# Software-pipelined LayerNorm, dilated block-max attention and FFN kernel: hi/lo float32r products and hand-placed semaphores on five engines

A Trainium2 kernel in raw Bass, reviewed for correctness before it was run.

## The reference

~~~python
import numpy as np
import jax
import jax.numpy as jnp
def _softmax(x, axis=-1):
    return jax.nn.softmax(x, axis=axis)
def _gelu(x):
    return jax.nn.gelu(x, approximate=True)
def _silu(x):
    return jax.nn.silu(x)
def _sigmoid(x):
    return jax.nn.sigmoid(x)
def _layernorm(x, axis=-1, eps=1e-05):
    m = jnp.mean(x, axis=axis, keepdims=True)
    v = jnp.var(x, axis=axis, keepdims=True)
    return (x - m) / jnp.sqrt(v + eps)
def _scatter_add(tgt, idx, src, axis=0):
    return tgt.at[idx].add(src)
def _segment_sum(src, seg, n):
    return jax.ops.segment_sum(src, seg, n)
kernel_name = 'mk_prb_d1_jaxref_r4_0bb327'
def setup_inputs(seed: int=0):
    np.random.seed(seed)
    _w = jnp.asarray
    def _L0_attn_setup():
        import jax, jax.numpy as jnp
        import numpy as np
        H = 16
        SEG = 512
        DIL = 8
        BLOCK_M = 64
        key = jax.random.key(seed)
        k1, k2, k3 = jax.random.split(key, 3)
        B, M, D = (2, 2048, 256)
        x = jax.random.normal(k1, (B, M, D), dtype=jnp.float32)
        Wqkv = jax.random.normal(k2, (3 * D, D), dtype=jnp.float32) * 0.02
        Wout = jax.random.normal(k3, (D, D), dtype=jnp.float32) * 0.02
        return {'x': x, 'Wqkv': Wqkv, 'Wout': Wout}
    _L0_attn_in = _L0_attn_setup()
    def _L0_ffn_setup():
        import jax, jax.numpy as jnp
        import numpy as np
        HIDDEN = 256
        INTER = 1024
        key = jax.random.key(seed)
        k1, k2, k3, k4, k5 = jax.random.split(key, 5)
        hidden_states = jax.random.normal(k1, (4, 512, HIDDEN), dtype=jnp.float32)
        W1 = jax.random.normal(k2, (HIDDEN, INTER), dtype=jnp.float32) * (1.0 / np.sqrt(HIDDEN))
        b1 = jax.random.normal(k3, (INTER,), dtype=jnp.float32) * 0.02
        W2 = jax.random.normal(k4, (INTER, HIDDEN), dtype=jnp.float32) * (1.0 / np.sqrt(INTER))
        b2 = jax.random.normal(k5, (HIDDEN,), dtype=jnp.float32) * 0.02
        return {'hidden_states': hidden_states, 'W1': W1, 'b1': b1, 'W2': W2, 'b2': b2}
    _L0_ffn_in = _L0_ffn_setup()
    _d = {'L0_attn_x': _L0_attn_in['x'], 'L0_attn_Wqkv': _L0_attn_in['Wqkv'], 'L0_attn_Wout': _L0_attn_in['Wout'], 'L0_ffn_W1': _L0_ffn_in['W1'], 'L0_ffn_b1': _L0_ffn_in['b1'], 'L0_ffn_W2': _L0_ffn_in['W2'], 'L0_ffn_b2': _L0_ffn_in['b2']}
    _x0 = _d['L0_attn_x']
    _d['L0_attn_x'] = jax.random.normal(jax.random.fold_in(jax.random.key(seed), 1), (16, 1024, 256), dtype=_x0.dtype)
    del _x0
    return _d
def reference(L0_attn_x, L0_attn_Wqkv, L0_attn_Wout, L0_ffn_W1, L0_ffn_b1, L0_ffn_W2, L0_ffn_b2):
    def _L0_attn_ref(x, Wqkv, Wout):
        import jax, jax.numpy as jnp
        import numpy as np
        H = 16
        SEG = 512
        DIL = 8
        BLOCK_M = 64
        B, M, D = x.shape
        hd = D // H
        scale = hd ** (-0.5)
        S = M // SEG
        Kn = SEG // DIL
        nb = SEG // BLOCK_M
        qkv = jnp.einsum('bmd,ed->bme', x, Wqkv).reshape(B, M, 3, H, hd)
        qkv = jnp.transpose(qkv, (2, 0, 3, 1, 4))
        q, k, v = (qkv[0] * scale, qkv[1], qkv[2])
        q4 = q.reshape(B, H, S, SEG, hd)
        k4 = k.reshape(B, H, S, SEG, hd)[:, :, :, ::DIL]
        v4 = v.reshape(B, H, S, SEG, hd)[:, :, :, ::DIL]
        scores = jnp.einsum('bhspd,bhskd->bhspk', q4, k4)
        scores = scores.reshape(B, H, S, nb, BLOCK_M, Kn)
        c = jnp.max(scores, axis=4, keepdims=True)
        w = jnp.exp(scores - c)
        den = jnp.sum(w, axis=-1) + 1e-10
        num = jnp.einsum('bhsnmk,bhskd->bhsnmd', w, v4)
        out = num / den[..., None]
        out = out.reshape(B, H, M, hd)
        out = jnp.transpose(out, (0, 2, 1, 3)).reshape(B, M, D)
        return jnp.einsum('bmd,ed->bme', out, Wout)
    def _L0_ffn_ref(hidden_states, W1, b1, W2, b2):
        import jax, jax.numpy as jnp
        import numpy as np
        HIDDEN = 256
        INTER = 1024
        h = jax.nn.relu(jnp.einsum('bsh,hi->bsi', hidden_states, W1) + b1)
        return jnp.einsum('bsi,ih->bsh', h, W2) + b2
    x = L0_attn_x
    xn = _layernorm(x, axis=-1)
    x = x + _L0_attn_ref(xn, L0_attn_Wqkv, L0_attn_Wout) + _L0_ffn_ref(xn, L0_ffn_W1, L0_ffn_b1, L0_ffn_W2, L0_ffn_b2)
    return x
_drawn_inputs = setup_inputs
def setup_inputs(seed=0):
    import zlib
    import numpy as np
    out = dict(_drawn_inputs(seed))
    spreads = {}
    factors = {'L0_attn_Wqkv': 5.357, 'L0_attn_Wout': 5.332, 'L0_ffn_b1': 4.93, 'L0_ffn_b2': 3.541}
    for name, (base, spread) in spreads.items():
        noise = np.random.default_rng([zlib.crc32(name.encode()), seed]).standard_normal(out[name].shape)
        drawn = base * np.exp(spread * noise) if base else spread * noise
        out[name] = jnp.asarray(drawn.astype(out[name].dtype))
    for name, factor in factors.items():
        out[name] = (out[name] * factor).astype(out[name].dtype)
    return out
~~~

## The kernel

A first version; none has passed the check yet.

The kernel computes `x + attention(LN(x)) + FFN(LN(x))` over 32 segments of 512 tokens. Each step normalises and projects segment `s+2`, runs attention for `s+1`, and runs the FFN and output projection for `s`. Most matrix products use float32r operands split into a rounded part and a residual. Scores pack the four hi/lo combinations of 32 channels into one 128-row contraction. All eight PSUM banks are shared through counted semaphores, and a runtime loop covers the steady state.

~~~python
from contextlib import ExitStack
import concourse.bass as bass
from concourse import mybir
F32 = mybir.dt.float32
F32R = mybir.dt.float32r
ALU = mybir.AluOpType
ACT = mybir.ActivationFunctionType
AX = mybir.AxisListType
P = 128
H = 16
HD = 16
SEG = 512
DIL = 8
BLOCK_M = 64
KEYS = SEG // DIL
T = SEG // P
NB = SEG // BLOCK_M
PB = P // NB
PAIRS = H // 2
QUADS = 2
D = H * HD
DH = D // P
EPS = 1e-5
GUARD = 1e-10
def ln_attention_ffn(nc, x, wq_t, wkv_t, wout_t, w1, b1, w2, b2, out):
    NSEG = x.shape[0] * x.shape[1] // SEG
    INTER = w1.shape[1]
    NH = INTER // P
    SCALE = float(HD) ** -0.5
    HBUF = 4
    LAG = 2
    YB = 2
    PAIR_ORDER = [half * (PAIRS // 2) + j for j in range(PAIRS // 2) for half in range(DH)]
    PACKED = 16 * 8
    assert D == 256 and x.shape[2] == D and NSEG % 2 == 0 and NH == PAIRS and 2 * KEYS == P
    assert T == 4 and PB * NB == P
    x_rows = x.rearrange("b (s p t) d -> (b s) p t d", p=P, t=T)
    out_rows = out.rearrange("b (s p t) d -> (b s) p t d", p=P, t=T)
    with ExitStack() as ctx:
        def sb(name, shape, dt):
            return ctx.enter_context(nc.sbuf_tensor(name, shape, dt))
        def sem(name):
            return ctx.enter_context(nc.semaphore(name))
        identity = sb("identity", [P, P], F32)
        kv_mask = sb("kv_mask", [P, 2 * D], F32)
        head_ones = sb("head_ones", [P, 2 * HD], F32)
        minus_half = sb("minus_half", [P, T], F32)
        b1_cols = sb("b1_cols", [P, NH], F32)
        b2_rows = sb("b2_rows", [P, D], F32)
        wq = [sb(f"wq_{n}", [P, DH, D], F32R) for n in ("hi", "lo")]
        wkv = [sb(f"wkv_{n}", [P, DH, 2 * D], F32R) for n in ("hi", "lo")]
        wout = [sb(f"wout_{n}", [P, DH, D], F32R) for n in ("hi", "lo")]
        w1s = [sb(f"w1_{n}", [P, DH, INTER], F32R) for n in ("hi", "lo")]
        w2s = [sb(f"w2_{n}", [P, NH, D], F32R) for n in ("hi", "lo")]
        x_raw = sb("x_raw", [P, 2, T, D], F32)
        x_b2 = sb("x_b2", [P, 2, T, D], F32)
        stats = sb("stats", [P, T, 6], F32)
        mean_var = sb("mean_var", [P, T, 2], F32)
        var_eps = sb("var_eps", [P, T], F32)
        rstd = sb("rstd", [P, T], F32)
        xn = sb("xn", [P, T, D], F32)
        xt = [sb(f"xt_{n}", [P, 2, DH, SEG], F32R) for n in ("hi", "lo")]
        xkey = [sb(f"xkey_{n}", [P, DH, P], F32R) for n in ("hi", "lo")]
        q_part = [sb(f"q_{n}", [P, DH, SEG], F32R) for n in ("hi", "lo")]
        q_pack = sb("q_pack", [P, PAIRS, SEG], F32R)
        kv = sb("kv", [P, 2, 2 * D], F32)
        k_part = [sb(f"k_{n}", [P, DH, P], F32R) for n in ("hi", "lo")]
        k_pack = sb("k_pack", [P, PAIRS, P], F32R)
        s_max = sb("s_max", [P, PAIRS, NB], F32)
        w_exp = sb("w_exp", [P, PAIRS, SEG], F32)
        num = sb("num", [P, QUADS, SEG], F32)
        den = sb("den", [P, QUADS, SEG], F32)
        att = sb("att", [P, QUADS, SEG], F32)
        att_part = [sb(f"att_{n}", [P, 2, QUADS, SEG], F32R) for n in ("hi", "lo")]
        h_full = sb("h_full", [P, HBUF, SEG], F32)
        h_part = [sb(f"h_{n}", [P, HBUF, SEG], F32R) for n in ("hi", "lo")]
        y = sb("y", [P, 2, T, D], F32)
        w1_raw = w_exp[:].rearrange("p a b -> p (a b)")[:, 0:DH * INTER].rearrange("p (c n) -> p c n", c=DH)
        w2_raw = w_exp[:].rearrange("p a b -> p (a b)")[:, DH * INTER:].rearrange("p (c n) -> p c n", c=NH)
        wkv_raw = y[:].rearrange("p a b c -> p (a b c)")[:, 0:2 * DH * D].rearrange("p (c n) -> p c n", c=DH)
        wq_raw = y[:].rearrange("p a b c -> p (a b c)")[:, 2 * DH * D:3 * DH * D].rearrange("p (c n) -> p c n", c=DH)
        wout_raw = y[:].rearrange("p a b c -> p (a b c)")[:, 3 * DH * D:].rearrange("p (c n) -> p c n", c=DH)
        def bank(name):
            return ctx.enter_context(nc.psum_tensor(name, [P, SEG], F32))
        misc = [bank(f"misc{i}") for i in range(2)]
        h_bank = [bank(f"h_bank{i}") for i in range(2)]
        s_bank = [bank(f"s_bank{i}") for i in range(2)]
        y_bank = [bank(f"y_bank{i}") for i in range(YB)]
        const_loaded = sem("const_loaded")
        wqkv_loaded = sem("wqkv_loaded")
        w1_loaded = sem("w1_loaded")
        w2_loaded = sem("w2_loaded")
        identity_zero = sem("identity_zero")
        consts_made = sem("consts_made")
        masks_zero = sem("masks_zero")
        masks_made = sem("masks_made")
        w_hi = sem("w_hi")
        w_lo = sem("w_lo")
        x_loaded = [sem(f"x_loaded{i}") for i in range(2)]
        x_b2_ready = sem("x_b2_ready")
        stats_part = sem("stats_part")
        stats_ready = sem("stats_ready")
        var_ready = sem("var_ready")
        rstd_ready = sem("rstd_ready")
        xn_ready = sem("xn_ready")
        xt_psum = sem("xt_psum")
        xt_hi = sem("xt_hi")
        xt_lo = sem("xt_lo")
        xkey_hi = sem("xkey_hi")
        xkey_lo = sem("xkey_lo")
        q_psum = sem("q_psum")
        q_hi = sem("q_hi")
        q_lo = sem("q_lo")
        pair_packed = [sem(f"pair_packed{j}") for j in range(PAIRS // 2)]
        kv_psum = sem("kv_psum")
        kv_ready = sem("kv_ready")
        kt_psum = sem("kt_psum")
        k_hi = sem("k_hi")
        k_lo = sem("k_lo")
        s_psum = sem("s_psum")
        max_ready = sem("max_ready")
        s_shifted = sem("s_shifted")
        w_ready = sem("w_ready")
        pv_psum = sem("pv_psum")
        num_ready = sem("num_ready")
        den_ready = sem("den_ready")
        rden_ready = sem("rden_ready")
        att_ready = sem("att_ready")
        att_hi = sem("att_hi")
        att_lo = sem("att_lo")
        h_psum = sem("h_psum")
        h_ready = sem("h_ready")
        h_hi = sem("h_hi")
        h_lo = sem("h_lo")
        h_used = sem("h_used")
        y_psum = sem("y_psum")
        y_ready = sem("y_ready")
        y_stored = [sem(f"y_stored{i}") for i in range(2)]
        def wait(eng, s, value):
            if not isinstance(value, int) or value > 0:
                eng.wait_ge(s, value)
        def iterations(eng, step):
            step(-2, 0, False, False, True)
            step(-1, 1, False, True, True)
            step(0, 0, True, True, True)
            step(1, 1, True, True, True)
            with eng.Fori(1, NSEG // 2 - 1) as half:
                step(half * 2, 0, True, True, True)
                step(half * 2 + 1, 1, True, True, True)
            step(NSEG - 2, 0, True, True, False)
            step(NSEG - 1, 1, True, False, False)
        splits = [(wkv_raw, wkv, wqkv_loaded, 32), (wq_raw, wq, wqkv_loaded, 32), (w1_raw, w1s, w1_loaded, 16),
                  (w2_raw, w2s, w2_loaded, 32), (wout_raw, wout, w2_loaded, 32)]
        def f32(tile):
            return tile.bitcast(F32)
        block = ctx.enter_context(nc.Block())
        @block.sync
        def _(sp):
            def step(s, par, ffn, attention, norm):
                if norm:
                    wait(sp, x_b2_ready, s + 1)
                    wait(sp, xn_ready, s + 1)
                    sp.dma_start(x_raw[:, par], x_rows[s + 2]).then_inc(x_loaded[par], 16)
                if isinstance(s, int) and s == -2:
                    sp.dma_start(wq_raw, wq_t.rearrange("(c p) n -> p c n", p=P)).then_inc(wqkv_loaded, 16)
                    sp.dma_start(wkv_raw, wkv_t.rearrange("(c p) n -> p c n", p=P)).then_inc(wqkv_loaded, 16)
                    sp.dma_start(w1_raw, w1.rearrange("(c p) n -> p c n", p=P)).then_inc(w1_loaded, 16)
                    sp.dma_start(w2_raw, w2.rearrange("(c p) n -> p c n", p=P)).then_inc(w2_loaded, 16)
                    sp.dma_start(wout_raw, wout_t.rearrange("(c p) n -> p c n", p=P)).then_inc(w2_loaded, 16)
                    sp.dma_start(b1_cols[:], b1).then_inc(const_loaded, 16)
                    sp.dma_start(b2_rows[:], b2.partition_broadcast(P)).then_inc(const_loaded, 16)
                if norm:
                    wait(sp, s_psum, (s + 2) * PAIRS)
                    wait(sp, k_hi, s + 3)
                    wait(sp, k_lo, s + 3)
                    for j in range(PAIRS // 2):
                        for r, part in enumerate((0, 0, 1, 1)):
                            sp.dma_start(f32(k_pack[32 * r:32 * r + 32, j::PAIRS // 2, :]),
                                         f32(k_part[part][32 * j:32 * j + 32])).then_inc(pair_packed[j], 16)
                    wait(sp, q_hi, (s + 3) * DH)
                    wait(sp, q_lo, (s + 3) * DH)
                    for j in range(PAIRS // 2):
                        for r, part in enumerate((0, 1, 0, 1)):
                            sp.dma_start(f32(q_pack[32 * r:32 * r + 32, j::PAIRS // 2, :]),
                                         f32(q_part[part][32 * j:32 * j + 32])).then_inc(pair_packed[j], 16)
                if ffn:
                    wait(sp, y_ready, (s + 1) * YB)
                    sp.dma_start(out_rows[s], y[:, par]).then_inc(y_stored[par], 16)
            iterations(sp, step)
            for par in range(2):
                sp.wait_ge(y_stored[par], 16 * (NSEG // 2))
        @block.gpsimd
        def _(pool):
            pool.memset(minus_half[:], -0.5).then_inc(consts_made, 1)
            pool.memset(identity[:], 0.0).then_inc(identity_zero, 1)
            pool.wait_ge(identity_zero, 1)
            pool.affine_select(out=identity[:], in_=identity[:], compare_op=ALU.not_equal, fill=1.0,
                               base=0, pattern=[[-1, P]], channel_multiplier=1).then_inc(consts_made, 1)
            def inverse_deviation(s):
                wait(pool, stats_ready, s + 3)
                wait(pool, xn_ready, s + 2)
                pool.tensor_scalar(var_eps[:], mean_var[:, :, 1], EPS, None, ALU.add).then_inc(var_ready, 1)
                wait(pool, var_ready, s + 3)
                wait(pool, consts_made, 2)
                pool.tensor_tensor(rstd[:], var_eps[:], minus_half[:], ALU.pow).then_inc(rstd_ready, 1)
            def hidden_lo(s, i):
                n = s * NH + i
                wait(pool, h_ready, n + 1)
                wait(pool, h_hi, n + 1)
                wait(pool, h_used, n - HBUF + 1)
                pool.tensor_tensor(h_part[1][:, i % HBUF], h_full[:, i % HBUF], f32(h_part[0][:, i % HBUF]),
                                   ALU.subtract).then_inc(h_lo, 1)
            def attention_out(s, quad):
                wait(pool, rden_ready, s * QUADS + quad + 1)
                wait(pool, num_ready, s * QUADS + quad + 1)
                wait(pool, att_hi, (s - 1) * QUADS + quad + 1)
                pool.tensor_tensor(att[:, quad], num[:, quad], den[:, quad], ALU.mult).then_inc(att_ready, 1)
            def attention_lo(s, quad, par):
                wait(pool, att_ready, s * QUADS + quad + 1)
                wait(pool, att_hi, s * QUADS + quad + 1)
                pool.tensor_tensor(att_part[1][:, par, quad], att[:, quad], f32(att_part[0][:, par, quad]),
                                   ALU.subtract).then_inc(att_lo, 1)
            def residual(s, par):
                if isinstance(s, int) and s == -1:
                    pool.wait_ge(const_loaded, 32)
                wait(pool, x_loaded[1 - par], residual_loads(s, par))
                wait(pool, y_ready, s * YB)
                pool.tensor_tensor(x_b2[:, 1 - par], x_raw[:, 1 - par],
                                   b2_rows[:].unsqueeze(1).to_broadcast([P, T, D]), ALU.add).then_inc(x_b2_ready, 1)
            def residual_loads(s, par):
                return (s + 1 - (1 - par)) * 8 + 16
            def step(s, par, ffn, attention, norm):
                for i in range(NH):
                    if ffn:
                        hidden_lo(s, i)
                        if i in (0, 4):
                            attention_out(s, i // 4)
                        if i in (2, 5):
                            attention_lo(s, 0 if i == 2 else 1, par)
                    if i == 2 and norm:
                        inverse_deviation(s)
                    if i == 6 and attention:
                        residual(s, par)
            iterations(pool, step)
        @block.scalar
        def _(act):
            def split_hi(n):
                raw, parts, loaded, count = splits[n]
                act.wait_ge(loaded, count)
                act.copy(parts[0][:], raw).then_inc(w_hi, 1)
            def hidden(s, i):
                n = s * NH + i
                if isinstance(s, int) and s == 0 and i == 0:
                    act.wait_ge(const_loaded, 32)
                wait(act, h_psum, n + 1)
                wait(act, h_lo, n - HBUF + 1)
                wait(act, h_used, n - HBUF + 1)
                act.activation(h_part[0][:, i % HBUF], h_bank[i % 2][:], ACT.Relu,
                               bias=b1_cols[:, i:i + 1]).then_inc(h_hi, 1)
                act.activation(h_full[:, i % HBUF], h_bank[i % 2][:], ACT.Relu,
                               bias=b1_cols[:, i:i + 1]).then_inc(h_ready, 1)
            def exponential(s, n):
                pair = PAIR_ORDER[n]
                wait(act, s_shifted, (s + 1) * PAIRS + n + 1)
                act.activation(w_exp[:, pair], w_exp[:, pair], ACT.Exp).then_inc(w_ready, 1)
            def attention_hi(s, quad, par):
                wait(act, att_ready, s * QUADS + quad + 1)
                wait(act, y_psum, (s - 1) * YB)
                act.copy(att_part[0][:, par, quad], att[:, quad]).then_inc(att_hi, 1)
            def attention_drain(s, quad):
                n = (s + 1) * QUADS + quad + 1
                wait(act, pv_psum, n)
                wait(act, att_ready, n - QUADS)
                act.copy(num[:, quad], misc[0][:]).then_inc(num_ready, 1)
                act.add(den[:, quad], misc[1][:], GUARD).then_inc(den_ready, 1)
            def step(s, par, ffn, attention, norm):
                if isinstance(s, int) and s == -1:
                    for n in range(2, len(splits)):
                        split_hi(n)
                for i in range(NH):
                    if ffn:
                        hidden(s, i)
                        if i in (1, 5):
                            attention_hi(s, i // 4, par)
                    if attention and i >= 1:
                        exponential(s, i - 1)
                if norm:
                    for c in range(DH):
                        wait(act, xt_psum, (s + 2) * DH + c + 1)
                        act.copy(xt[0][:, par, c], misc[c][:]).then_inc(xt_hi, 1)
                        act.copy(xkey[0][:, c].rearrange("p (a k) -> p a k", a=2),
                                 misc[c][:, 0:P:2].unsqueeze(1).to_broadcast([P, 2, KEYS])).then_inc(xkey_hi, 1)
                if attention:
                    exponential(s, PAIRS - 1)
                if norm:
                    wait(act, kt_psum, s + 3)
                    act.copy(k_part[0][:].rearrange("p c k -> p (c k)"), misc[1][:, 0:DH * P]).then_inc(k_hi, 1)
                if attention:
                    attention_drain(s, 0)
                if norm:
                    for m in range(DH):
                        wait(act, q_psum, (s + 2) * DH + m + 1)
                        act.copy(q_part[0][:, m], misc[m][:]).then_inc(q_hi, 1)
                if attention:
                    attention_drain(s, 1)
            for n in range(2):
                split_hi(n)
            iterations(act, step)
        @block.vector
        def _(dve):
            def split_lo(n):
                raw, parts, loaded, count = splits[n]
                dve.wait_ge(loaded, count)
                dve.wait_ge(w_hi, n + 1)
                dve.tensor_tensor(parts[1][:], raw, f32(parts[0][:]), ALU.subtract).then_inc(w_lo, 1)
            dve.memset(kv_mask[:], 0.0).then_inc(masks_zero, 1)
            dve.memset(head_ones[:], 0.0).then_inc(masks_zero, 1)
            dve.wait_ge(masks_zero, 2)
            mask = kv_mask[:].rearrange("p (w a b d) -> p w a b d", w=2, a=PAIRS, b=2)
            for b in range(2):
                rows = slice(b * KEYS, (b + 1) * KEYS)
                dve.memset(mask[rows, 0, :, b, :], SCALE).then_inc(masks_made, 1)
                dve.memset(mask[rows, 1, :, b, :], 1.0).then_inc(masks_made, 1)
                dve.memset(head_ones[rows, b * HD:(b + 1) * HD], 1.0).then_inc(masks_made, 1)
            def statistics(s, par):
                wait(dve, x_loaded[par], (s + 2 - par) * 8 + 16)
                for t in range(T):
                    op = dve.bn_stats(stats[:, t], x_raw[:, par, t])
                op.then_inc(stats_part, 1)
                wait(dve, stats_part, s + 3)
                wait(dve, var_ready, s + 2)
                for t in range(T):
                    op = dve.bn_aggr(mean_var[:, t], stats[:, t])
                op.then_inc(stats_ready, 1)
            def normalise(s, par):
                wait(dve, stats_ready, s + 3)
                wait(dve, rstd_ready, s + 3)
                wait(dve, xt_psum, (s + 2) * DH)
                for t in range(T):
                    op = dve.tensor_scalar(xn[:, t], x_raw[:, par, t], mean_var[:, t, 0:1], rstd[:, t:t + 1],
                                           ALU.subtract, ALU.mult)
                op.then_inc(xn_ready, 1)
            def shift_scores(s, n):
                pair = PAIR_ORDER[n]
                ps = s_bank[n % 2][:].rearrange("p (t n i) -> p t n i", t=T, n=NB)
                wait(dve, s_psum, (s + 1) * PAIRS + n + 1)
                dve.tensor_reduce(s_max[:, pair], ps.rearrange("p t n i -> p n t i"), AX.XY,
                                  ALU.max).then_inc(max_ready, 1)
                if n == 0:
                    wait(dve, pv_psum, (s + 1) * QUADS)
                wait(dve, max_ready, (s + 1) * PAIRS + n + 1)
                top = s_max[:, pair].unsqueeze(1).unsqueeze(3).to_broadcast([P, T, NB, PB])
                dve.tensor_tensor(w_exp[:, pair].rearrange("p (t n i) -> p t n i", t=T, n=NB), ps, top,
                                  ALU.subtract).then_inc(s_shifted, 1)
            def invert_den(s, quad):
                wait(dve, den_ready, s * QUADS + quad + 1)
                dve.reciprocal(den[:, quad], den[:, quad]).then_inc(rden_ready, 1)
            def project_in(s, par):
                for c in range(DH):
                    wait(dve, xt_hi, (s + 2) * DH + c + 1)
                    dve.tensor_tensor(xt[1][:, par, c], misc[c][:], f32(xt[0][:, par, c]),
                                      ALU.subtract).then_inc(xt_lo, 1)
                    wait(dve, xkey_hi, (s + 2) * DH + c + 1)
                    dve.tensor_tensor(xkey[1][:, c].rearrange("p (a k) -> p a k", a=2),
                                      misc[c][:, 0:P:2].unsqueeze(1).to_broadcast([P, 2, KEYS]),
                                      f32(xkey[0][:, c]).rearrange("p (a k) -> p a k", a=2),
                                      ALU.subtract).then_inc(xkey_lo, 1)
                if isinstance(s, int) and s == -2:
                    dve.wait_ge(masks_made, 6)
                wait(dve, kv_psum, s + 3)
                dve.tensor_tensor(kv[:, par], misc[0][:], kv_mask[:], ALU.mult).then_inc(kv_ready, 1)
                wait(dve, kt_psum, s + 3)
                wait(dve, k_hi, s + 3)
                dve.tensor_tensor(k_part[1][:].rearrange("p c k -> p (c k)"), misc[1][:, 0:DH * P],
                                  f32(k_part[0][:]).rearrange("p c k -> p (c k)"), ALU.subtract).then_inc(k_lo, 1)
                for m in range(DH):
                    wait(dve, q_hi, (s + 2) * DH + m + 1)
                    dve.tensor_tensor(q_part[1][:, m], misc[m][:], f32(q_part[0][:, m]),
                                      ALU.subtract).then_inc(q_lo, 1)
            def step(s, par, ffn, attention, norm):
                if isinstance(s, int) and s == -1:
                    for n in range(2, len(splits)):
                        split_lo(n)
                if ffn:
                    invert_den(s, 0)
                if attention:
                    for n in (0, 1):
                        shift_scores(s, n)
                if norm:
                    statistics(s, par)
                if attention:
                    shift_scores(s, 2)
                if ffn:
                    invert_den(s, 1)
                if attention:
                    for n in (3, 4):
                        shift_scores(s, n)
                if norm:
                    normalise(s, par)
                if attention:
                    for n in (5, 6, 7):
                        shift_scores(s, n)
                if norm:
                    project_in(s, par)
                if ffn:
                    wait(dve, x_b2_ready, s + 1)
                    wait(dve, y_stored[par], (s - par) * 8)
                    for b in range(YB):
                        wait(dve, y_psum, s * YB + b + 1)
                        dve.tensor_tensor(y[:, par, 2 * b:2 * b + 2],
                                          y_bank[b][:].rearrange("p (t d) -> p t d", t=2),
                                          x_b2[:, par, 2 * b:2 * b + 2], ALU.add).then_inc(y_ready, 1)
            for n in range(2):
                split_lo(n)
            iterations(dve, step)
        @block.tensor
        def _(pe):
            def three_products(ps, pairs, start, stop, alone=True):
                for c, (stationary, moving) in enumerate(pairs):
                    for n, (a, b) in enumerate(((0, 0), (0, 1), (1, 0))):
                        mm = pe.matmul(ps, stationary[a], moving[b], start=start and c == 0 and n == 0,
                                       stop=stop and c == len(pairs) - 1 and n == 2, skip_group_check=not alone)
                return mm
            def first_product(s, i, par):
                n = s * NH + i
                if isinstance(s, int) and s == 0 and i == 0:
                    pe.wait_ge(w_lo, 3)
                wait(pe, h_hi, n - 1)
                wait(pe, h_ready, n - 1)
                three_products(h_bank[i % 2][:],
                               [([w[:, c, i * P:(i + 1) * P] for w in w1s], [x_[:, par, c] for x_ in xt])
                                for c in range(DH)], True, True).then_inc(h_psum, 1)
            def second_product(s, i):
                n = s * NH + i
                if isinstance(s, int) and s == 0 and i == 0:
                    pe.wait_ge(w_lo, len(splits))
                wait(pe, h_hi, n + 1)
                wait(pe, h_lo, n + 1)
                for t in range(T):
                    if i == 0 and t % 2 == 0:
                        wait(pe, y_ready, (s - 1) * YB + t // 2 + 1)
                    mm = three_products(y_bank[t // 2][:, (t % 2) * D:(t % 2 + 1) * D],
                                        [([h[:, i % HBUF, t * P:(t + 1) * P] for h in h_part],
                                          [w[:, i, :] for w in w2s])], i == 0 and t % 2 == 0, False, alone=False)
                mm.then_inc(h_used, 1)
            def output_product(s, par):
                wait(pe, att_hi, (s + 1) * QUADS)
                wait(pe, att_lo, (s + 1) * QUADS)
                for t in range(T):
                    mm = three_products(y_bank[t // 2][:, (t % 2) * D:(t % 2 + 1) * D],
                                        [([a[:, par, m, t * P:(t + 1) * P] for a in att_part],
                                          [w[:, m, :] for w in wout]) for m in range(DH)],
                                        False, t % 2 == 1, alone=False)
                    if t % 2 == 1:
                        mm.then_inc(y_psum, 1)
            def scores(s, n):
                pair = PAIR_ORDER[n]
                if n % 2 == 0:
                    wait(pe, pair_packed[n // 2], (s + 2) * PACKED)
                wait(pe, s_shifted, (s + 1) * PAIRS + n - 1)
                pe.matmul(s_bank[n % 2][:], k_pack[:, pair], q_pack[:, pair], start=True,
                          stop=True).then_inc(s_psum, 1)
            def transpose_x(s, first):
                wait(pe, xn_ready, s + 3)
                if isinstance(s, int) and s == -2:
                    pe.wait_ge(consts_made, 2)
                for c in range(DH):
                    wait(pe, (num_ready, den_ready)[c], (s + 1) * QUADS)
                    if first:
                        wait(pe, q_lo, (s + 2) * DH)
                    for t in range(T):
                        mm = pe.transpose(misc[c][:, t * P:(t + 1) * P], xn[:, t, c * P:(c + 1) * P], identity[:])
                    mm.then_inc(xt_psum, 1)
            def keys_values(s, par):
                if isinstance(s, int) and s == -2:
                    pe.wait_ge(w_lo, 2)
                for ready in (xt_hi, xt_lo, xkey_hi, xkey_lo):
                    wait(pe, ready, (s + 3) * DH)
                three_products(misc[0][:], [([k[:, c] for k in xkey], [w[:, c] for w in wkv]) for c in range(DH)],
                               True, True).then_inc(kv_psum, 1)
            def transpose_k(s, par):
                wait(pe, kv_ready, s + 3)
                for m in range(DH):
                    mm = pe.transpose(misc[1][:, m * P:(m + 1) * P], kv[:, par, m * P:(m + 1) * P], identity[:])
                mm.then_inc(kt_psum, 1)
            def queries(s, par, attention):
                for m in range(DH):
                    if attention:
                        wait(pe, (num_ready, den_ready)[m], (s + 1) * QUADS + 1)
                    else:
                        wait(pe, k_lo, s + 3)
                    three_products(misc[m][:], [([w[:, c, m * P:(m + 1) * P] for w in wq],
                                                 [x_[:, par, c] for x_ in xt]) for c in range(DH)],
                                   True, True).then_inc(q_psum, 1)
            def weighted_values(s, quad, par, norm):
                wait(pe, w_ready, (s + 1) * PAIRS + PAIRS - (2 if quad == 0 else 0) + (1 if quad == 0 else 0))
                for b, (drained, stationary) in enumerate((
                        (num_ready, lambda p: kv[:, 1 - par, D + 32 * p:D + 32 * p + 32]),
                        (den_ready, lambda p: head_ones[:]))):
                    if quad == 0 and norm:
                        wait(pe, (kv_ready, k_lo)[b], s + 3)
                    elif quad == 0:
                        wait(pe, drained, (s + 1) * QUADS)
                    elif norm:
                        wait(pe, q_lo, (s + 2) * DH + b + 1)
                    else:
                        wait(pe, drained, (s + 1) * QUADS + 1)
                    for j in range(PAIRS // QUADS):
                        pair = quad * (PAIRS // QUADS) + j
                        mm = pe.matmul(misc[b][32 * j:32 * j + 32, :], stationary(pair), w_exp[:, pair],
                                       start=True, stop=True)
                mm.then_inc(pv_psum, 1)
            def step(s, par, ffn, attention, norm):
                for i in range(NH):
                    if ffn:
                        first_product(s, i, par)
                        if i >= LAG:
                            second_product(s, i - LAG) if i < NH - 1 else None
                    if attention:
                        scores(s, i)
                if norm:
                    transpose_x(s, not ffn)
                if ffn:
                    second_product(s, NH - 3)
                    second_product(s, NH - 2)
                if norm:
                    keys_values(s, par)
                    transpose_k(s, par)
                if attention:
                    weighted_values(s, 0, par, norm)
                if norm:
                    queries(s, par, attention)
                if ffn:
                    second_product(s, NH - 1)
                if attention:
                    weighted_values(s, 1, par, norm)
                if ffn:
                    output_product(s, par)
            iterations(pe, step)
def kernel(L0_attn_x, L0_attn_Wqkv, L0_attn_Wout, L0_ffn_W1, L0_ffn_b1, L0_ffn_W2, L0_ffn_b2):
    import numpy as np
    import concourse.bacc as bacc
    from concourse.bass_utils import run_bass_kernel_spmd
    wqkv = np.asarray(L0_attn_Wqkv)
    arrays = {
        "x": np.asarray(L0_attn_x),
        "wq_t": wqkv[:D].T,
        "wkv_t": wqkv[D:].T,
        "wout_t": np.asarray(L0_attn_Wout).T,
        "w1": np.asarray(L0_ffn_W1),
        "b1": np.asarray(L0_ffn_b1).reshape(-1, P).T,
        "w2": np.asarray(L0_ffn_W2),
        "b2": np.asarray(L0_ffn_b2),
    }
    arrays = {name: np.ascontiguousarray(a) for name, a in arrays.items()}
    nc = bacc.Bacc("TRN2", target_bir_lowering=False, num_devices=1)
    args = [nc.dram_tensor(name, a.shape, mybir.dt.from_np(a.dtype), kind="ExternalInput").ap()
            for name, a in arrays.items()]
    out = nc.dram_tensor("out", arrays["x"].shape, F32, kind="ExternalOutput").ap()
    ln_attention_ffn(nc, *args, out)
    r = run_bass_kernel_spmd(nc, [arrays], core_ids=[0])
    return r.results[0]["out"]
~~~

## The check

The check is the build for the chip, then a run in the instruction-level simulator with its race detector on. The run must end, and the outputs must be finite and agree with the reference within bounds. The ways it can end:

A. it passes
B. a data race: two accesses to the same memory (SBUF, PSUM or DRAM) that nothing orders, a PSUM bank conflict among them
C. a semaphore race: a wait that different increments can meet, or an increment or clear that is not ordered with a wait and can change what the wait sees
D. deadlock or hang: instructions wait on each other for ever, whether the build finds the cycle, the simulator stops, or the run times out
E. NaN or inf turns up in an output or on the way
F. wrong values: finite, but they differ from the reference by more than the check allows
G. a read of memory that was never written or still holds another tile's data, or an access out of bounds
H. the build refuses the kernel: no space, an operand or instruction that the hardware rules do not allow, or a check of the builder such as low-precision accumulation
I. the chip stops the program with an error

## The review, before the run

**Least trusted place: `misc[c]` in the projection stage.** ACT copies `misc[c]` to `xt[0]` and increments `xt_hi`. It then reads the same bank again for `xkey[0]`. DVE waits only for `xt_hi` before reading `misc[c]` for `xt[1]`, so the ACT `xkey` read and the DVE `xt` read are unordered and will overlap. Both are reads, so the values are safe under a conventional race rule. The Trainium skill's PSUM page says that ACT and DVE reads of one bank and quadrant also collide on the chip. A detector that counts read pairs would report this. All writers are ordered: `keys_values` waits for `xt_hi`, `xt_lo`, `xkey_hi` and `xkey_lo` at `(s+3)*DH`.

**Other PSUM reuse.**
- `weighted_values` quad 0 waits for `kv_ready` and `k_lo`. Queries wait for the first drain of each bank. Quad 1 waits for `q_lo`. The next `transpose_x` waits for the second drain.
- Without norm (s=30), the drain counts are 62 and 63, which match.
- `h_bank` reuse waits for both ACT reads of product n-2. `s_bank` reuse waits for `s_shifted` at g-1.
- `y_bank`: only `t%2==0`, `i==0` starts. The start clears the bank's written-bits, so the other half overwrites on its first product. This is the single-start idiom of the PSUM page.

**Counts.**
- `pair_packed[j]` gets 8 DMAs × 16 = 128 per segment. The wait is `(s+2)*128`, and SP repacks only after `s_psum >= (s+2)*8`, so no early increment can satisfy it.
- `x_loaded`: statistics waits for 16, 16, 32, 32 at s=-2..1, and residual waits for 16, 16, 32 at s=-1..1. Both are right, and a reload needs `xn_ready` and `x_b2_ready` at `s+1`.
- Quad 0 needs positions 0, 2, 4, 6 of `PAIR_ORDER`. Its wait reduces to 7 exponentials, which is correct.
- `y_stored` ends at 16 × 16 = 256. The loop covers s=2..29, and `x_rows[s+2]` stays at or below 31.

**SBUF reuse.**
- `w_exp` waits for `pv_psum >= (s+1)*2`. `xn` waits for `xt_psum`.
- `q_part` and `k_part` are protected because PE has waited for every pack before the new `q_psum` or `kt_psum`.
- `num` and `den` wait for `att_ready`, `att_part` for `y_psum`, and `h_part` for `h_used` and `h_lo`.
- The raw weights alias `w_exp` and `y`. DVE waits for `w_hi` before each residual split, and it finishes the splits before its first write there.
- Same-engine read-after-write has its own waits: `stats_part`, `stats_ready`, `max_ready`, `var_ready`, `att_ready`.

**Deadlock.** DVE `normalise` needs Pool's `rstd` at i=2. That needs `att_hi` from ACT at i=1, which needs Pool's `attention_out` at i=0 and DVE's first reciprocal. The chain closes without a cycle. PE reaches `scores(s,7)` needing only shift 5. Second products 0–4, 5, 6 and 7 each run once.

**Space.** SBUF is about 204,900 bytes per partition against roughly 212,992 usable. PSUM takes exactly eight banks, and there are about 55 semaphores.

**Layout.** Token is `4p+t`, so keys are t=0 with even p, and the block is `p//16`. Both match the slices. `kv_mask` zeroes the other head and applies 0.25 to K. Pair and channel order agree with `wout_t`. `b1` lands as `[128, 8]`.

**Uninitialised reads.** All four row groups and eight pairs of the packed tiles are written. `misc[0]` and `misc[1]` are filled on all 128 partitions before each drain.

**Numerics.** Dropping only lo×lo is near fp32. Scores keep all four terms. Denominators are positive.

**Build risks.** These are float32r tiles filled by bitcast DMA, Pool `pow`, `act.add` with 1e-10, and many runtime wait values. Nothing shown forbids them.

Chances: A 52%, B 26%, C 2%, D 3%, E 1%, F 4%, G 2%, H 9%, I 1%.

Forecast: A.

## The result

The version failed with a data race.

~~~text
PsumBankConflict: PSUM bank conflict (core 0): DVE READ(misc0) and the earlier Activation READ(misc0) both use PSUM bank 0, partitions 0-31, and nothing orders them: the earlier instruction is Activation instruction #4 and engine DVE is only synchronized with Activation instructions through #3. Two engines may not access one 2048-byte PSUM bank within the same 32-partition quadrant at the same time, reads included and whether or not their bytes overlap (here partitions 0-127 on Activation and 0-127 on DVE): the bank is one single-ported RAM per partition and the hardware does not arbitrate. On trn2 the NEFF runs to completion and NRT reports TRAINIUM_NC_ERROR_TYPE_PSUM_COLLISION (NRT_EXEC_COMPLETED_WITH_ERR, code 1004), a colliding read can return corrupted data and a colliding Activation or DVE write is mostly dropped; measured for every pairing of a PE write, an Activation read or write and a DVE read or write in one block, clean across quadrants and across banks. Order the two with a semaphore wait, or put them on different banks. (neuron-cc's scheduler fences such pairs, in a pass concourse does not run; Tile serializes the accesses to each PSUM bank.)
Prior Instruction I-782 : ACT TensorCopy out=[dt.float32r@xkey_hi_set:[[256, 128], [1, 128]]] in=[dt.float32@misc0_set:[[512, 128], [0, 2], [2, 64]]]  update:S[xkey_hi]++1
Current Instruction I-1414 : DVE TensorTensor wait:S[xt_hi]>=1 out=[dt.float32r@xt_lo_set:[[2048, 128], [1, 512]]] in=[dt.float32@misc0_set:[[512, 128], [1, 512]], dt.float32@xt_hi_set:[[2048, 128], [1, 512]]] op=AluOpType.subtract  update:S[xt_lo]++1
~~~

## The repair

A later version passed the same check. Against the failing version:

~~~diff
--- before.py
+++ after.py
@@ -45,6 +45,7 @@
         kv_mask = sb("kv_mask", [P, 2 * D], F32)
         head_ones = sb("head_ones", [P, 2 * HD], F32)
         minus_half = sb("minus_half", [P, T], F32)
+        eps = sb("eps", [P, T], F32)
         b1_cols = sb("b1_cols", [P, NH], F32)
         b2_rows = sb("b2_rows", [P, D], F32)
         wq = [sb(f"wq_{n}", [P, DH, D], F32R) for n in ("hi", "lo")]
@@ -170,7 +171,6 @@
                     sp.dma_start(b1_cols[:], b1).then_inc(const_loaded, 16)
                     sp.dma_start(b2_rows[:], b2.partition_broadcast(P)).then_inc(const_loaded, 16)
                 if norm:
-                    wait(sp, s_psum, (s + 2) * PAIRS)
                     wait(sp, k_hi, s + 3)
                     wait(sp, k_lo, s + 3)
                     for j in range(PAIRS // 2):
@@ -192,6 +192,7 @@
         @block.gpsimd
         def _(pool):
             pool.memset(minus_half[:], -0.5).then_inc(consts_made, 1)
+            pool.memset(eps[:], EPS).then_inc(consts_made, 1)
             pool.memset(identity[:], 0.0).then_inc(identity_zero, 1)
             pool.wait_ge(identity_zero, 1)
             pool.affine_select(out=identity[:], in_=identity[:], compare_op=ALU.not_equal, fill=1.0,
@@ -199,9 +200,9 @@
             def inverse_deviation(s):
                 wait(pool, stats_ready, s + 3)
                 wait(pool, xn_ready, s + 2)
-                pool.tensor_scalar(var_eps[:], mean_var[:, :, 1], EPS, None, ALU.add).then_inc(var_ready, 1)
+                wait(pool, consts_made, 3)
+                pool.tensor_tensor(var_eps[:], mean_var[:, :, 1], eps[:], ALU.add).then_inc(var_ready, 1)
                 wait(pool, var_ready, s + 3)
-                wait(pool, consts_made, 2)
                 pool.tensor_tensor(rstd[:], var_eps[:], minus_half[:], ALU.pow).then_inc(rstd_ready, 1)
             def hidden_lo(s, i):
                 n = s * NH + i
@@ -327,11 +328,13 @@
                 for t in range(T):
                     op = dve.bn_stats(stats[:, t], x_raw[:, par, t])
                 op.then_inc(stats_part, 1)
-                wait(dve, stats_part, s + 3)
-                wait(dve, var_ready, s + 2)
+            def mean_variance(s):
                 for t in range(T):
                     op = dve.bn_aggr(mean_var[:, t], stats[:, t])
                 op.then_inc(stats_ready, 1)
+            def statistics_done(s):
+                wait(dve, stats_part, s + 3)
+                wait(dve, var_ready, s + 2)
             def normalise(s, par):
                 wait(dve, stats_ready, s + 3)
                 wait(dve, rstd_ready, s + 3)
@@ -358,9 +361,9 @@
             def project_in(s, par):
                 for c in range(DH):
                     wait(dve, xt_hi, (s + 2) * DH + c + 1)
+                    wait(dve, xkey_hi, (s + 2) * DH + c + 1)
                     dve.tensor_tensor(xt[1][:, par, c], misc[c][:], f32(xt[0][:, par, c]),
                                       ALU.subtract).then_inc(xt_lo, 1)
-                    wait(dve, xkey_hi, (s + 2) * DH + c + 1)
                     dve.tensor_tensor(xkey[1][:, c].rearrange("p (a k) -> p a k", a=2),
                                       misc[c][:, 0:P:2].unsqueeze(1).to_broadcast([P, 2, KEYS]),
                                       f32(xkey[0][:, c]).rearrange("p (a k) -> p a k", a=2),
@@ -390,8 +393,12 @@
                     statistics(s, par)
                 if attention:
                     shift_scores(s, 2)
+                if norm:
+                    statistics_done(s)
                 if ffn:
                     invert_den(s, 1)
+                if norm:
+                    mean_variance(s)
                 if attention:
                     for n in (3, 4):
                         shift_scores(s, n)
@@ -463,7 +470,7 @@
             def transpose_x(s, first):
                 wait(pe, xn_ready, s + 3)
                 if isinstance(s, int) and s == -2:
-                    pe.wait_ge(consts_made, 2)
+                    pe.wait_ge(consts_made, 3)
                 for c in range(DH):
                     wait(pe, (num_ready, den_ready)[c], (s + 1) * QUADS)
                     if first:
~~~

## Which parts matter

Each of these was run through the same check:

- only the part of the repair at lines 48 to 48 (from `b1_cols = sb("b1_cols", [P, NH], F32)`) of the failing version: failed with a data race, as before
- only the part of the repair at lines 330 to 335 (from `wait(dve, stats_part, s + 3)`) of the failing version: deadlocked ("DeadlockException: Deadlock detected! / simulate(): machine quiescent with 18 timeline(s) still parked — deadlock: /   core 0 I-1403: parked on SemWait { wait: SyncWait { sync_type: semaphore, id: 114, ant_name: Some("stats_ready"), wait_mode: sem_ge_imm, wait_value: Some(1), wait_reg: None }, receive_overhead_ns: 11 }")
- only the part of the repair at lines 361 to 363 (from `dve.tensor_tensor(xt[1][:, par, c], misc[c][:], f32(xt[0][:, par, c]),`) of the failing version: passed the check

## Why

**The fault.** In the scalar block's `step`, ACT reads the transposed tokens in each `misc[c]` bank twice, with a separate semaphore for each read. `act.copy(xt[0][:, par, c], misc[c][:]).then_inc(xt_hi, 1)` comes first. The copy into `xkey[0]`, which reads `misc[c][:, 0:P:2]` and increments `xkey_hi`, comes second.

In `project_in`, DVE does `wait(dve, xt_hi, (s + 2) * DH + c + 1)` and then reads `misc[c][:]` to form `xt[1]`. Its wait on `xkey_hi` stands only after that instruction. The DVE read is therefore ordered after ACT's first read of the bank and not after its second.

**The message, counted out.** ACT's first two instructions are the two `split_hi` copies. The first step is `s = -2` with only `norm` set, so ACT's next instruction, #3, is the `xt[0]` copy for `c = 0`. Instruction #4 is the `xkey[0]` copy for `c = 0`. The DVE wait value is `(-2 + 2) * 2 + 0 + 1 = 1`, which is the printed `wait:S[xt_hi]>=1`. That wait synchronises DVE with ACT through #3, as the tool says, while #4 may still be reading `misc0`. Both accesses cover partitions 0-127 of bank 0.

The completion of #3 both wakes DVE and is followed at once by #4 on ACT, so the code invites the overlap. The same order is written for `misc[1]` and for every step with `norm`. The run stopped at the first instance.

**What removes it.** The repair moves `wait(dve, xkey_hi, (s + 2) * DH + c + 1)` above the first subtract. ACT increments `xkey_hi` once per `c`, so the value means that the second ACT read of this same bank is complete. Both DVE reads then follow both ACT reads. The run with only this move passed the check, so it is sufficient for the check. It is a cure: a real completion wait now separates the two engines, at the price of DVE starting after the second ACT copy.

**What has nothing to do with it.**
- The `eps` tile alone failed with a data race, as before. The change from `tensor_scalar` to `tensor_tensor` on Pool and the new `consts_made` count of 3 belong with it and change no access to PSUM.
- Splitting `statistics` into three functions touches only SBUF. Taken alone at lines 330 to 335 it deadlocked, because the edit was incomplete. In DVE code order `statistics` comes before `normalise`. The `bn_aggr` loop that increments `stats_ready` has left `statistics` for `mean_variance`, which nothing then calls. Every later wait on `stats_ready` is left without its increment, and the parked wait is for value 1. This is no defect of the failing version.
- Dropping `wait(sp, s_psum, (s + 2) * PAIRS)` also plays no part. The remaining wait on `k_lo` already follows those scores: `k_lo` follows `kt_psum`, which PE increments after that step's scores in its program order.

**Not settled.** The evidence does not show what the other edits gain. The message proves missing order, not that the two reads overlapped in the simulated timing.

## On a chip

Yes, it can do harm on a chip. The Trainium skill's PSUM page reports that an ACT read against a DVE read on one bank and quadrant raises `PSUM_COLLISION` (status 1004), and that colliding readers mostly get wrong data, so `xkey[0]` and `xt[1]` could both be corrupted. This rests on that page and on the tool message; no chip run of this kernel is shown.

## The review in hindsight

The review named the exact pair as its least trusted place and cited the rule that forbids it, yet it forecast A, with B at 26%. The wrong step was to lean on "Both are reads, so the values are safe under a conventional race rule." The next sentence already showed that this rule does not fit PSUM, since a collision on the chip corrupts reads, and "A detector that counts read pairs would report this" left the deciding question open.

"All writers are ordered" then closed the place with an argument about writes. A PSUM bank needs order between engines on the same quadrant even when nobody writes. The description of case B names a PSUM bank conflict among the data races, so nothing supported applying a reads-are-free rule.

The code gave a contrast. For `q_part` and `k_part`, DVE waits for the one read that ACT makes of those bank contents (`q_hi`, `k_hi`). For `h_bank`, which ACT also reads twice, PE waits for both `h_hi` and `h_ready`. Only `misc[c]` in `project_in` lets a second engine in after the first of two reads.

## What to carry to other kernels

For each PSUM bank, list every access by every engine, reads included, and require a completion wait between any two engines on the same bank and quadrant. When one engine reads a bank several times with separate semaphores, the next engine must be ordered after the last of those reads, not just after an earlier one whose SBUF result it happens to need. Once a written rule forbids a pair and no line of code orders it, count that as a failure and not as a doubt.
